# A change to a kernel

A Trainium2 kernel in raw Bass. Each change is traced through the code before it is run; then its result is given, and at the end why.

## The inputs

From the reference program:

~~~python
kernel_name = 'mk_hybrid_d2_jaxref_r8_7d5246'
~~~

The reference program's inputs, by name, type and shape:

~~~text
L0_attn_a_x: float32 [1, 1024, 256]
L0_attn_a_Wq: float32 [256, 256]
L0_attn_a_Wk: float32 [256, 256]
L0_attn_a_Wv: float32 [256, 256]
L0_attn_a_Wo: float32 [256, 256]
L0_attn_b_w_in: float32 [1024, 256]
L0_attn_b_w_out: float32 [256, 512]
L0_attn_b_conv_w: float32 [512, 1, 4]
L0_attn_b_conv_b: float32 [512]
L0_attn_b_D: float32 [512]
L0_ffn_w12: float32 [8, 256, 256]
L0_ffn_w3: float32 [8, 256, 128]
L0_ffn_router_w: float32 [8, 256]
L0_ffn_expert_bias: float32 [8]
L0_ffn_sw1: float32 [1024, 256]
L0_ffn_sw2: float32 [1024, 256]
L0_ffn_sw3: float32 [256, 1024]
L1_attn_a_A_log: float32 [256, 16]
L1_attn_a_D: float32 [256]
L1_attn_a_x_proj_w: float32 [160, 256]
L1_attn_a_dt_proj_w: float32 [256, 128]
L1_attn_a_dt_proj_b: float32 [256]
L1_attn_b_Wq: float32 [256, 4096]
L1_attn_b_Wk: float32 [256, 512]
L1_attn_b_Wv: float32 [256, 512]
L1_attn_b_Wo: float32 [4096, 256]
L1_attn_b_q_norm_w: float32 [128]
L1_attn_b_k_norm_w: float32 [128]
L1_ffn_gate_w: float32 [16, 256]
L1_ffn_wg: float32 [16, 256, 128]
L1_ffn_wu: float32 [16, 256, 128]
L1_ffn_wd: float32 [16, 128, 256]
~~~

## The kernel

This version passes the check below. Parts that the changes do not touch are left out, as marked.

~~~python
from contextlib import ExitStack
import concourse.bass as bass
from concourse import mybir
F32 = mybir.dt.float32
F32R = mybir.dt.float32r
BF16 = mybir.dt.bfloat16
ALU = mybir.AluOpType
ACT = mybir.ActivationFunctionType
AX = mybir.AxisListType.X
P = 128
T, D = 1024, 256
NT = T // P
DC = D // P
HALF = 512
# ... lines 15 to 17 left out
class Steps:
    def __init__(self, eng, sem):
        self.eng, self.sem, self.n = eng, sem, 0
    def then(self, ins):
        self.n += 1
        ins.then_inc(self.sem, 1)
        self.eng.wait_ge(self.sem, self.n)
class Sems:
# ... lines 26 to 29 left out
    def __call__(self, name):
        self.all.append(self.nc.alloc_semaphore(f"{self.tag}_{name}"))
# ... lines 32 to 35 left out
class Core:
    def __init__(self, nc, ctx):
        def sb(name, shape, dt=F32):
            return ctx.enter_context(nc.sbuf_tensor(name, shape, dt))
        self.nc = nc
        self.x = sb("stream", [P, NT, D])
        self.xnT = sb("xnT", [P, DC, T])
        self.xnT_high = sb("xnT_high", [P, DC, T], F32R)
        self.xnT_low = sb("xnT_low", [P, DC, T], F32R)
        self.ident = sb("ident", [P, P])
        self.zeros = sb("zeros", [P, HALF], BF16)
        self.minus_half = sb("minus_half", [P, NT])
        self.acc = ctx.enter_context(nc.psum_tensor("acc", [P, 4, HALF], F32))
        self.aux = ctx.enter_context(nc.psum_tensor("aux", [P, 4, HALF], F32))
def start(i):
    return isinstance(i, int) and i == 0
def pipeline(eng, steps, stages, body, done=0, lead=None):
# ... lines 53 to 70 left out
        sem = ctx.enter_context(Sems(nc, "start"))
# ... lines 72 to 86 left out
class Norm:
    def __init__(self, nc, core, ctx, sem, tag, whole=True):
        def sb(name, shape, dt=F32):
            return ctx.enter_context(nc.sbuf_tensor(f"{tag}_{name}", shape, dt))
        self.core = core
# ... lines 92 to 105 left out
    def vector(self, dve):
# ... lines 107 to 113 left out
        def scale(q):
# ... lines 115 to 118 left out
        def low(q):
# ... lines 120 to 130 left out
    def gpsimd(self, pool):
        for q in range(NT // 2):
            two = slice(2 * q, 2 * q + 2)
# ... lines 134 to 158 left out
def ffn_layer(nc, core, tag, up_dram, down_dram, router_dram, bias_dram, comb_dram, shared):
    routed = E - shared
    UP = DC * 2 * P
    SLOTS = 4
    with ExitStack() as ctx:
        def sb(name, shape, dt=F32):
            return ctx.enter_context(nc.sbuf_tensor(f"{tag}_{name}", shape, dt))
        sem = ctx.enter_context(Sems(nc, tag))
# ... lines 167 to 172 left out
        weighted = sb("weighted", [P, SLOTS, HALF])
        high = sb("high", [P, SLOTS, HALF], F32R)
        low = sb("low", [P, SLOTS, HALF], F32R)
# ... lines 176 to 208 left out
        small = sem("small")
        added = sem("added")
        acc, aux = core.acc, core.aux
# ... lines 212 to 243 left out
        def _(pool):
# ... lines 245 to 251 left out
            def weigh(i, j):
                pool.wait_ge(comb_in[j // 2 % 2], 32 * i + 16 * (j // 4) + 16)
                pool.wait_ge(hidden_ready, 8 * i + j + 1)
                if not (start(i) and j < SLOTS):
                    pool.wait_ge(low_ready, 8 * i + j - SLOTS + 1)
                pool.tensor_tensor(weighted[:, j % SLOTS], hidden[:, j % SLOTS],
                                   comb_all[:, j // 2 % 2, j % 2 * HALF:(j % 2 + 1) * HALF], ALU.mult).then_inc(weighted_ready, 1)
# ... lines 259 to 296 left out
        def _(dve):
# ... lines 298 to 315 left out
            wide = [P, NT, routed]
# ... lines 317 to 359 left out
        def _(pe):
# ... lines 361 to 403 left out
            for q in range(4):
                pe.matmul(acc[:, q, :], core.zeros[:, 0:P], core.zeros[:, :], start=True, stop=True,
                          skip_group_check=True)
            pipeline(pe, 2 * E, [(0, up), (SLOTS, down)], 8, 3, 2 * SLOTS)
HEADS, KV, HD = 32, 4, 128
GQ = HEADS // KV
# ... lines 410 to 412 left out
def gqa_layer(nc, core, wq_dram, wkv_dram, wo_dram, norm_w_dram, cos_dram, sin_dram):
    with ExitStack() as ctx:
        def sb(name, shape, dt=F32):
            return ctx.enter_context(nc.sbuf_tensor(f"gqa_{name}", shape, dt))
        sem = ctx.enter_context(Sems(nc, "gqa"))
# ... lines 418 to 422 left out
        wo = sb("wo", [P, 4, D])
# ... lines 424 to 438 left out
        probsT = sb("probsT", [P, 4, T])
        neg_max = sb("neg_max", [P, 16])
        bias = sb("bias", [P, 16])
        row_sum = sb("row_sum", [P, 16])
# ... lines 443 to 470 left out
        wo_in = [sem("wo_in0"), sem("wo_in1")]
# ... lines 472 to 485 left out
        exp_done = sem("exp_done")
# ... lines 487 to 489 left out
        chunk_turned = sem("chunk_turned")
# ... lines 491 to 494 left out
        wo_done = sem("wo_done")
        added = sem("added")
        acc, aux = core.acc, core.aux
# ... lines 498 to 500 left out
        def wide(j):
# ... lines 502 to 504 left out
        def flat(ap):
            return ap.rearrange("p a b -> p (a b)")
# ... lines 507 to 521 left out
        def steady(eng, stages, done=0):
# ... lines 523 to 594 left out
        def _(act):
# ... lines 596 to 612 left out
            def split(i, j):
                if j % NT == 0:
# ... lines 615 to 619 left out
                    act.activation(w_q_high[:, s, :], w_q[:, s, :], ACT.Copy).then_inc(w_q_high_ready, 1)
# ... lines 621 to 628 left out
            def exp(i, j):
                act.wait_ge(bias_ready, 32 * i + j + 1)
                act.activation(probs[:, j % 4, 0:width(j)], scores(j), ACT.Exp, bias=bias[:, j % 16:j % 16 + 1],
                               scale=q_scale[:, j // NT % 2, tile_of(j):tile_of(j) + 1],
                               accum_out=row_sum[:, j % 16:j % 16 + 1]).then_inc(exp_done, 1)
            def scale_wide(i, j):
                if wide(j):
                    act.wait_ge(inv_ready, 32 * i + j + 1)
                    act.activation(probs[:, j % 4, 0:width(j)], probs[:, j % 4, 0:width(j)], ACT.Copy,
                                   scale=row_inv[:, j % 16:j % 16 + 1]).then_inc(wide_scaled, 1)
            def copy_first(i, j):
                for c, (bank, a, b, scalar) in enumerate(turns(j)):
                    if scalar:
                        act.wait_ge(chunk_turned, 48 * i + 3 * (j // 2) + 2)
                        act.activation(probsT[:, j % 4, a:b], aux[:, bank, 0:b - a], ACT.Copy).then_inc(first_copied, 1)
            def copy_oT(i, j):
                if j % NT >= NT - 2:
                    c = j % NT - (NT - 2)
                    act.wait_ge(pv_done, 32 * i + j + 1)
                    if not (start(i) and j < 4 * NT):
                        act.wait_ge(wo_done, NT * (2 * i + j // (2 * NT)) - NT)
                    act.activation(oT[:, j // NT % 4, c * HALF:(c + 1) * HALF], aux[:, 2 + c, :], ACT.Copy).then_inc(oT_copied, 1)
            steady(act, [(4, squares), (TURN, copy_first), (12, exp), (13, scale_wide), (WEIGH + 1, copy_oT), (0, split)])
        @block.vector
        def _(dve):
# ... lines 654 to 659 left out
            for kind in range(2):
                if kind == 1:
                    dve.wait_ge(tables_ready, 3)
                dve.tensor_scalar(cos_w[kind], core.xnT[:, 0, :], norm_w[:, kind:kind + 1], None, ALU.mult).then_inc(tables_ready, 1)
                dve.tensor_scalar(sin_w[kind][0:64, :], core.xnT[0:64, 1, :], norm_w[0:64, kind:kind + 1], None, ALU.mult).then_inc(tables_ready, 1)
                dve.tensor_scalar(sin_w[kind][64:128, :], core.xnT[64:128, 1, :], norm_w[64:128, kind:kind + 1], -1.0,
                                  ALU.mult, ALU.mult).then_inc(tables_ready, 1)
            dve.wait_ge(tables_ready, 6)
            def rotate(src, cols, kind, straight_out, turned_out, done):
                dve.tensor_tensor(straight_out, src, cos_w[kind][:, cols], ALU.mult)
                dve.tensor_tensor(turned_out[0:64], src[64:128], sin_w[kind][64:128, cols], ALU.mult)
                dve.tensor_tensor(turned_out[64:128], src[0:64], sin_w[kind][0:64, cols], ALU.mult).then_inc(done, 1)
# ... lines 672 to 676 left out
            for n in range(KV + 2):
                if n < KV:
                    dve.wait_ge(k_squared, NT * n + NT)
                    dve.tensor_scalar(k_scale[:, n, :], k_scale[:, n, :], 1.0 / HD, RMS_EPS, ALU.mult, ALU.add).then_inc(k_mean_ready, 1)
                if 1 <= n < KV + 1:
# ... lines 682 to 684 left out
                    dve.tensor_tensor(k_tokens[:, g], k_tokens[:, g], k_scale[:, g, :].unsqueeze(2).to_broadcast([P, NT, HD]),
                                      ALU.mult).then_inc(k_normed, 1)
# ... lines 687 to 696 left out
            def mean_square(i, j):
                if j % NT == 5:
                    h = 4 * i + j // NT
                    dve.wait_ge(square_sum, h + 1)
                    dve.tensor_scalar(mean_sq[:, j // NT % 2, :], acc[:, 0, 0:NT], RMS_EPS * HD, None, ALU.add).then_inc(mean_ready, 1)
            def row_max(i, j):
# ... lines 703 to 708 left out
                dve.tensor_tensor(bias[:, j % 16:j % 16 + 1], neg_max[:, j % 16:j % 16 + 1],
                                  q_scale[:, j // NT % 2, tile_of(j):tile_of(j) + 1], ALU.mult).then_inc(bias_ready, 1)
            def normalise(i, j):
                n = 32 * i + j
                dve.wait_ge(exp_done, n + 1)
                dve.reciprocal(row_inv[:, j % 16:j % 16 + 1], row_sum[:, j % 16:j % 16 + 1]).then_inc(inv_ready, 1)
                if not wide(j):
                    dve.wait_ge(inv_ready, n + 1)
                    dve.tensor_scalar(probs[:, j % 4, 0:width(j)], probs[:, j % 4, 0:width(j)], row_inv[:, j % 16:j % 16 + 1],
                                      None, ALU.mult).then_inc(narrow_scaled, 1)
# ... lines 719 to 728 left out
            def copy_rest(i, j):
                for c, (bank, a, b, scalar) in enumerate(turns(j)):
                    if not scalar:
                        dve.wait_ge(chunk_turned, 48 * i + 3 * (j // 2) + (3 if wide(j) else 1))
                        dve.tensor_copy(probsT[:, j % 4, a:b], aux[:, bank, 0:b - a]).then_inc(rest_copied, 1)
            def add(i, j):
                t = wo_tile(i, j)
                if t is not None:
                    dve.wait_ge(wo_done, wo_index(i, j) + 1)
                    dve.tensor_tensor(core.x[:, t, :], core.x[:, t, :], acc[:, 3, 0:D], ALU.add).then_inc(added, 1)
# ... lines 739 to 747 left out
        def _(pe):
# ... lines 749 to 781 left out
            def project(i, j):
# ... lines 783 to 787 left out
                if c == 0:
                    pe.wait_ge(w_q_low_ready, h + 1)
                    if not (start(i) and j < OUT + NT):
                        pe.wait_ge(added, wo_index(i, j - OUT + 3) + 1)
# ... lines 792 to 795 left out
                for k in range(DC):
                    for m, (a, b) in enumerate(three(w_q_high[:, s, k * HD:(k + 1) * HD], w_q_low[:, s, k * HD:(k + 1) * HD],
                                                     core.xnT_high[:, k, c * HALF:(c + 1) * HALF], core.xnT_low[:, k, c * HALF:(c + 1) * HALF])):
                        last = pe.matmul(acc[:, 3, :], a, b, start=k + m == 0, stop=(k, m) == (DC - 1, 2))
                last.then_inc(projected, 1)
            def sum_squares(i, j):
                if j % NT == 5:
                    pe.wait_ge(squared, 2 * (4 * i + j // NT) + 2)
                    if not (start(i) and j < NT):
                        pe.wait_ge(exp_done, 32 * i + j - 8)
# ... lines 806 to 809 left out
            def score(i, j):
# ... lines 811 to 819 left out
                else:
                    pe.wait_ge(exp_done, n - 1)
                if j % NT == 6:
                    pe.wait_ge(mean_ready, upto(4 * i + j // NT + 2, HEADS))
                for a in range(0, width(j), HALF):
                    b = min(width(j), a + HALF)
# ... lines 826 to 829 left out
            def turn(i, j):
                pair = 16 * i + j // 2
                first = start(i) and j < 2
                pe.wait_ge(wide_scaled if wide(j) else narrow_scaled, pair + 1)
                if first and not wide(j):
                    pe.wait_ge(k_roped, 2 * KV)
                for c, (bank, a, b, scalar) in enumerate(turns(j)):
                    if not first:
                        if not wide(j):
                            pe.wait_ge(first_copied, pair)
                        elif c == 0:
                            pe.wait_ge(rest_copied, 2 * pair)
                    if wide(j) and c == 1:
                        pe.wait_ge(rest_copied, 2 * pair + 1)
                    for s in range(a // P, b // P):
                        last = pe.transpose(aux[:, bank, s % 4 * P:(s % 4 + 1) * P],
                                            probs[:, j % 4, s * P:(s + 1) * P], core.ident[:, :])
                    last.then_inc(chunk_turned, 1)
            def weigh(i, j):
                t = tile_of(j)
                g = j // NT % KV
                pair = 16 * i + j // 2
                if j % NT < 2 and not (start(i) and j < NT):
                    pe.wait_ge(oT_copied, 2 * (4 * i + j // NT) - 1 + j % NT)
                if wide(j):
                    pe.wait_ge(first_copied, pair + 1)
                    pe.wait_ge(rest_copied, 2 * pair + 2)
                else:
                    pe.wait_ge(rest_copied, 2 * pair + 1)
                for s in range(t + 1):
                    last = pe.matmul(aux[:, 2 + t // 4, t % 4 * P:(t % 4 + 1) * P], v[:, g, s, :], probsT[:, j % 4, s * P:(s + 1) * P],
                                     start=(s == 0), stop=(s == t))
                last.then_inc(pv_done, 1)
            def out(i, j):
# ... lines 864 to 868 left out
                if t == 0:
                    pe.wait_ge(wo_in[p % 2], 32 * (i + p // 2) + 32)
# ... lines 871 to 873 left out
                if not (start(i) and wo_index(i, j) == 0):
                    pe.wait_ge(added, wo_index(i, j))
                for m in range(2):
                    slot = 2 * (p % 2) + m
                    last = pe.matmul(acc[:, 3, 0:D], oT[:, slot, t * P:(t + 1) * P], wo[:, slot, :], start=m == 0, stop=m == 1)
                last.then_inc(wo_done, 1)
            steady(pe, [(4, project), (4, sum_squares), (12, score), (OUT, out), (TURN, turn), (WEIGH, weigh)])
            for t in range(4):
                out(STEPS // 32, t)
H0, HD0 = 16, 16
PAIRS = H0 // 2
STACK = 3 * HD0
UNITS = 12
def masked_attention_layer(nc, core, wq_dram, wk_dram, wv_dram, wo_dram):
    SCALE = 1.0 / T ** 0.5
# ... lines 889 to 926 stand in the diff
        sem = ctx.enter_context(Sems(nc, "mat"))
        norm = Norm(nc, core, ctx, sem, "mat", whole=False)
        w = sb("w", [P, DC, 3 * D])
        w_high = sb("w_high", [P, DC, 3 * D], F32R)
        w_low = sb("w_low", [P, DC, 3 * D], F32R)
        wo = sb("wo", [P, DC, D])
        ones = sb("ones", [P, P])
        after = sb("after", [P, P])
# ... lines 935 to 938 left out
        masked_keys = sb("masked_keys", [P, NT])
        v = sb("v", [P, NT, D])
        v_now = sb("v_now", [P, H0, NT, HD0 + 1])
        v_later = sb("v_later", [P, NT, D])
        v_masked = sb("v_masked", [P, NT, D])
        high = sb("high", [P, 4, T], F32R)
        low = sb("low", [P, 4, T], F32R)
        qk = sb("qk", [P, PAIRS, 2, T], F32R)
        neg_max = sb("neg_max", [P, 2, 2, UNITS])
        bound = sb("bound", [P, H0, NT], F32R)
        row = sb("row", [2 * NT, 2, P], F32R)
        weight = sb("weight", [P, NT, H0])
# ... lines 951 to 959 stand in the diff
        w_low_ready = sem("w_low_ready")
        wo_in = sem("wo_in")
        ones_in = sem("ones_in")
        v_done = sem("v_done")
        v_ready = sem("v_ready")
# ... lines 965 to 967 left out
        v_masked_ready = sem("v_masked_ready")
# ... lines 969 to 971 left out
        qk_in = [sem(f"qk_in{p}") for p in range(PAIRS)]
# ... lines 973 to 975 left out
        bound_ready = sem("bound_ready")
        row_turned = sem("row_turned")
        row_ready = sem("row_ready")
        row_in = [sem("row_in0"), sem("row_in1")]
        key_scored = sem("key_scored")
        exp_done = sem("exp_done")
        weighed = sem("weighed")
# ... lines 983 to 996 stand in the diff
        def slot(kind, n):
            return slots[place[kind, n] % 3]
        def flat(ap):
            return ap.rearrange("p a b -> p (a b)")
        def query_unit(n):
            t, c = q_units()[n % UNITS]
            return n // UNITS, t, c, c * HALF, min((t + 1) * P, (c + 1) * HALF)
        def key_unit(n):
            b, c = k_units()[n % UNITS]
            return n // UNITS, b, c, max(b * P, c * HALF), (c + 1) * HALF
        block = ctx.enter_context(nc.Block())
        @block.sync
        def _(sp):
            for n, w_dram in enumerate((wq_dram, wk_dram, wv_dram)):
                sp.dma_start(w[:, :, n * D:(n + 1) * D], w_dram).then_inc(w_in, 16)
            sp.dma_start(wo[:, :, :], wo_dram).then_inc(wo_in, 16)
            sp.wait_ge(made, 1)
            for g in range(2):
                sp.dma_start(qk[64 * g + STACK:64 * g + STACK + 1, :, 1, :].bitcast(F32),
                             outT_head[0:1, :].unsqueeze(1).to_broadcast([1, PAIRS, T])).then_inc(ones_in, 16)
            def rows(p, side, r):
                return [qk[64 * g + r * HD0:64 * g + (r + 1) * HD0, p, side, :].bitcast(F32) for g in range(2)]
            for p in range(PAIRS):
                sp.wait_ge(low_ready, 2 if p < PAIRS // 2 else 4)
                half = p // 4
                for side, parts in ((0, (high, high, low)), (1, (high, low, high))):
                    for r, part in enumerate(parts):
                        for g in range(2):
                            a = (2 * (p % 4) + g) * HD0
                            sp.dma_start(rows(p, side, r)[g], part[a:a + HD0, 2 * side + half, :].bitcast(F32)).then_inc(qk_in[p], 16)
            for p in range(PAIRS):
                sp.wait_ge(row_ready, p + 1)
                for g in range(2):
                    sp.dma_start(qk[64 * g + STACK:64 * g + STACK + 1, p, 0, :].rearrange("a (t q) -> a t q", t=NT).bitcast(F32),
                                 row[g * NT:(g + 1) * NT, p % 2, :].bitcast(F32)).then_inc(row_in[p % 2], 16)
        @block.gpsimd
        def _(pool):
            pool.memset(outT_head[0:1, :], 1.0).then_inc(made, 1)
# ... lines 1035 to 1041 left out
            pool.iota(masked_keys[:, :], [[-P, NT]], base=T - 1, channel_multiplier=-1,
                      allow_small_or_imprecise_dtypes=True).then_inc(made, 1)
            pool.memset(v_now[:, :, :, HD0:HD0 + 1], 1.0).then_inc(made, 1)
            pool.wait_ge(made, 9)
            for g in range(2):
                rows = slice(64 * g, 64 * g + 64)
# ... lines 1048 to 1058 left out
            pool.affine_select(out=after[:, :], in_=after[:, :], compare_op=ALU.is_ge, fill=1.0,
                               base=0, pattern=[[1, P]], channel_multiplier=-1).then_inc(made, 1)
            pool.memset(v_later[:, NT - 1, :], 0.0).then_inc(later_ready, 1)
            pool.wait_ge(v_ready, 4)
            for t in range(NT - 2, -1, -1):
                pool.wait_ge(later_ready, NT - 1 - t)
# ... lines 1065 to 1075 stand in the diff
            for k in range(DC):
                act.activation(w_high[:, k, :], w[:, k, :], ACT.Copy).then_inc(w_high_ready, 1)
            norm.scalar(act)
            for n, m in enumerate(HALVES):
                act.wait_ge(projected, n + 1)
                act.activation(high[:, m, :], flat(acc[:, 2 * (n % 2):2 * (n % 2) + 2, :]), ACT.Copy).then_inc(high_ready, 1)
            for q in range(4):
                act.wait_ge(v_done, q + 1)
                act.activation(v[:, 2 * q:2 * q + 2, :], aux[:, q, :].rearrange("p (t d) -> p t d", t=2), ACT.Copy).then_inc(v_ready, 1)
            for kind, n in steps:
                if kind == "masked":
                    for q in (3 - 2 * n, 2 - 2 * n):
                        act.wait_ge(v_masked_done, 4 - q)
                        act.activation(v_masked[:, 2 * q:2 * q + 2, :], aux[:, 2 + q % 2, :].rearrange("p (t d) -> p t d", t=2),
                                       ACT.Copy).then_inc(v_masked_ready, 1)
                if kind == "row":
                    act.wait_ge(row_turned, n + 1)
                    if n >= 2:
                        act.wait_ge(row_in[n % 2], 32 * (n // 2))
                    act.activation(row[:, n % 2, :], slot("row", n)[0:2 * NT, 0, 0:P], ACT.Copy).then_inc(row_ready, 1)
# ... lines 1096 to 1126 stand in the diff
            for k in range(DC):
                dve.wait_ge(w_high_ready, k + 1)
                dve.tensor_tensor(w_low[:, k, :], w[:, k, :], w_high[:, k, :].bitcast(F32), ALU.subtract).then_inc(w_low_ready, 1)
            for n, m in enumerate(HALVES):
                dve.wait_ge(high_ready, n + 1)
# ... lines 1132 to 1138 stand in the diff
                                  negate=True).then_inc(max_ready, 1)
                if n % UNITS == UNITS - 1:
                    least = neg_max[:, p % 2, :, :]
                    dve.wait_ge(max_ready, n + 1)
                    dve.tensor_tensor(least[:, :, 4:8], least[:, :, 4:8], least[:, :, 8:12], ALU.min).then_inc(halves_met, 1)
# ... lines 1144 to 1169 stand in the diff
            pe.wait_ge(norm.low_ready, NT // 2)
            pe.wait_ge(w_low_ready, DC)
            for n, m in enumerate(HALVES):
                if n >= 2:
                    pe.wait_ge(low_ready, n - 1)
                for h in range(2):
                    for k in range(DC):
                        cols = slice(m * P, (m + 1) * P)
                        tokens = slice(h * HALF, (h + 1) * HALF)
# ... lines 1179 to 1182 left out
            for t in range(NT):
                for k in range(DC):
                    tokens = slice(t * P, (t + 1) * P)
                    for c, (a, b) in enumerate(three(core.xnT_high[:, k, tokens], core.xnT_low[:, k, tokens],
                                                     w_high[:, k, 2 * D:], w_low[:, k, 2 * D:])):
                        last = pe.matmul(aux[:, t // 2, t % 2 * D:(t % 2 + 1) * D], a, b, start=k + c == 0, stop=(k, c) == (DC - 1, 2))
# ... lines 1189 to 1193 left out
            def free(kind, n):
                i = place[kind, n]
                if i < 3:
                    return
                was, m = slotted[i - 3]
                if was == "query":
                    pe.wait_ge(max_ready, m + 1)
                elif was == "key":
# ... lines 1202 to 1209 stand in the diff
                        rows = slice(64 * g, 64 * g + 64)
                        last = pe.matmul(s[:, g, at:at + P], pick[rows, j, :], mask[rows, j, :], start=False, stop=j == 1)
                return last
            def query(n):
                p, t, c, a, z = query_unit(n)
                free("query", n)
                if n % UNITS == 0:
                    pe.wait_ge(qk_in[p], 32 * LOADS)
                s = slot("query", n)
                masked = c == t // 4
                for g in range(2):
                    rows = slice(64 * g, 64 * g + STACK)
# ... lines 1222 to 1226 left out
            def turn_row(n):
                free("row", n)
                pe.wait_ge(bound_ready, n + 1)
                pe.transpose(slot("row", n)[0:2 * NT, 0, 0:P],
                             bound[:, 2 * n:2 * n + 2, :].bitcast(F32).rearrange("p h t -> p (h t)"),
                             core.ident[:, :]).then_inc(row_turned, 1)
            def key(n):
                p, b, c, lo, hi = key_unit(n)
                free("key", n)
                if n == 0:
                    pe.wait_ge(ones_in, 32)
                if n % UNITS == 0:
                    pe.wait_ge(row_in[p % 2], 32 * (p // 2) + 32)
                s = slot("key", n)
                masked = c == b // 4
                for g in range(2):
                    rows = slice(64 * g, 64 * g + STACK + 1)
                    last = pe.matmul(s[:, g, 0:hi - lo], qk[rows, p, 1, b * P:(b + 1) * P], qk[rows, p, 0, lo:hi],
                                     start=True, stop=not masked)
# ... lines 1246 to 1273 stand in the diff
                    if n == 1 and t % 2:
                        pe.wait_ge(v_masked_ready, 1 if t == 3 else 2)
                    out_t = aux[:, 2 + t // 2 % 2, t % 2 * D:(t % 2 + 1) * D]
                    pe.matmul(out_t, after[:, :], v[:, t, :], start=True, stop=False)
                    last = pe.matmul(out_t, ones[:, :], v_later[:, t, :], start=False, stop=True)
                    if t % 2 == 0:
                        last.then_inc(v_masked_done, 1)
            for kind, n in steps:
                if kind == "query":
                    query(n)
                elif kind == "masked":
                    sum_masked(n)
                elif kind == "row":
                    turn_row(n)
                elif kind == "key":
# ... lines 1289 to 1311 stand in the diff
def conv_layer(nc, core, in_dram, out_dram, channel_dram):
    with ExitStack() as ctx:
        def sb(name, shape, dt=F32):
            return ctx.enter_context(nc.sbuf_tensor(f"conv_{name}", shape, dt))
        sem = ctx.enter_context(Sems(nc, "conv"))
# ... lines 1317 to 1320 left out
        w_out = sb("w_out", [P, NC, D])
# ... lines 1322 to 1341 left out
        added = sem("added")
        acc, aux = core.acc, core.aux
# ... lines 1344 to 1354 left out
        def _(act):
            norm.scalar(act)
            act.wait_ge(w_in_in, 16)
            for f in range(NC):
                act.activation(w_in_high[:, f], w_in[:, f], ACT.Copy).then_inc(w_high_ready, 1)
            for f in range(NC + 1):
                if f < NC:
# ... lines 1362 to 1364 left out
                    act.activation(xi[:, f % 2, TAPS - 1:], aux[:, 0:2, :].rearrange("p a b -> p (a b)"),
                                   ACT.Copy).then_inc(xi_ready, 1)
# ... lines 1367 to 1369 left out
                    act.activation(gate[:, f % 2], aux[:, 2:4, :].rearrange("p a b -> p (a b)"),
# ... lines 1371 to 1377 left out
        def _(dve):
# ... lines 1379 to 1384 left out
            for f in range(NC + 1):
                if f < NC:
# ... lines 1387 to 1389 left out
                    dve.tensor_scalar(conv[:, f % 2], xi[:, f % 2, 0:T], channel[:, f, 0:1], None, ALU.mult).then_inc(tap, 1)
                    for k in range(1, TAPS):
                        dve.wait_ge(tap, (TAPS - 1) * f + k)
                        dve.scalar_tensor_tensor(conv[:, f % 2], xi[:, f % 2, k:k + T], channel[:, f, k:k + 1],
                                                 conv[:, f % 2], ALU.mult, ALU.add).then_inc(tap if k < TAPS - 1 else conv_ready, 1)
                if f >= 1:
# ... lines 1396 to 1400 left out
                    dve.scalar_tensor_tensor(hidden[:, r % 2], conv[:, r % 2], channel[:, r, TAPS + 1:TAPS + 2],
                                             gate[:, r % 2], ALU.mult, ALU.mult).then_inc(hidden_ready, 1)
            dve.wait_ge(out_done, NC)
            for q in range(4):
                dve.tensor_tensor(core.x[:, 2 * q:2 * q + 2, :], core.x[:, 2 * q:2 * q + 2, :],
                                  acc[:, q, :].rearrange("p (t d) -> p t d", t=2), ALU.add).then_inc(added, 1)
        @block.tensor
        def _(pe):
# ... lines 1409 to 1413 left out
            for f in range(NC + 2):
                if f < NC:
                    pe.wait_ge(w_low_ready, f + 1)
                    for w, done, read in ((0, xi_done, xi_ready), (1, gate_done, gate_ready)):
# ... lines 1418 to 1425 left out
                        last.then_inc(done, 1)
# ... lines 1427 to 1434 left out
def scan_layer(nc, core, in_dram, bc_dram, dt_dram, channel_dram, a_log_dram):
    with ExitStack() as ctx:
        def sb(name, shape, dt=F32):
            return ctx.enter_context(nc.sbuf_tensor(f"scan_{name}", shape, dt))
        sem = ctx.enter_context(Sems(nc, "scan"))
# ... lines 1440 to 1447 left out
        low = sb("low", [P, T])
# ... lines 1449 to 1482 left out
        summed = sem("summed")
        y_ready = sem("y_ready")
        y_turned = sem("y_turned")
        added = sem("added")
        acc, aux = core.acc, core.aux
# ... lines 1488 to 1495 left out
        def _(pool):
# ... lines 1497 to 1507 left out
            for k in range(DC):
                pool.wait_ge(delta_ready, k + 1)
                pool.tensor_tensor(du[:, k], delta[:, k], core.xnT[:, k], ALU.mult).then_inc(du_ready, 1)
            pool.wait_ge(du_ready, DC)
            def multiply(i, j):
# ... lines 1513 to 1516 left out
                for k in range(DC):
                    pool.tensor_tensor(dbu[:, 2 * (j % 2) + k], du[:, k], b_all[:, j % 4], ALU.mult).then_inc(dbu_ready, 1)
            pipeline(pool, STATE, [(0, multiply)], 4, lead=8)
        @block.scalar
        def _(act):
            norm.scalar(act)
            act.wait_ge(low_done, 1)
            act.activation(low[:, :], acc[:, 0:2, :].rearrange("p a b -> p (a b)"), ACT.Copy).then_inc(low_ready, 1)
            act.wait_ge(channel_in, 32)
            act.activation(a[:, :, :], a[:, :, :], ACT.Exp).then_inc(a_ready, 1)
# ... lines 1527 to 1530 left out
            for k in range(DC):
                act.wait_ge(abs_ready, k + 1)
                act.activation(z[:, k], z[:, k], ACT.Exp, scale=-1.0).then_inc(soft, 1)
# ... lines 1534 to 1538 left out
            def copy_b(i, j):
# ... lines 1540 to 1543 left out
                act.activation(b_all[:, j % 4], aux[:, 0:2, :].rearrange("p a b -> p (a b)"), ACT.Copy).then_inc(b_ready, 1)
            def make_decay(i, j):
# ... lines 1546 to 1548 left out
                for k in range(DC):
                    act.activation(decay[:, 2 * (j % 2) + k], delta[:, k], ACT.Exp,
                                   scale=a[:, k, bass.ds(n, 1)]).then_inc(decay_ready, 1)
            pipeline(act, STATE, [(0, copy_b), (1, make_decay)], 4, lead=8)
        @block.vector
        def _(dve):
            norm.vector(dve)
            dve.wait_ge(a_ready, 1)
            dve.tensor_scalar(a[:, :, :], a[:, :, :], -1.0, None, ALU.mult).then_inc(a_ready, 1)
# ... lines 1558 to 1567 left out
            for k in range(DC):
                dve.wait_ge(abs_ready, k + 1)
                dve.tensor_scalar(delta[:, k], acc[:, 2 * k:2 * k + 2, :].rearrange("p a b -> p (a b)"),
                                  channel[:, k, 0:1], 0.0, ALU.add, ALU.max).then_inc(relu_ready, 1)
            for k in range(DC):
                dve.wait_ge(log_ready, k + 1)
                dve.wait_ge(relu_ready, k + 1)
                dve.tensor_tensor(delta[:, k], delta[:, k], z[:, k], ALU.add).then_inc(delta_ready, 1)
            def scan(i, j):
                n = 4 * i + j
                c_all = aux[:, 2:4, :].rearrange("p a b -> p (a b)")
                for k in range(DC):
# ... lines 1580 to 1584 left out
                    dve.tensor_tensor_scan(h[:, m], decay[:, m], dbu[:, m], 0.0, ALU.mult, ALU.add).then_inc(h_ready, 1)
# ... lines 1586 to 1603 left out
        def _(pe):
# ... lines 1605 to 1607 left out
            def project(out, w, rhs, chunks):
# ... lines 1609 to 1662 left out
        core = Core(nc, ctx)
# ... lines 1664 to 1673 left out
def layouts(inputs):
# ... lines 1675 to 1705 left out
    heads = [GQ * (n % KV) + n // KV for n in range(HEADS)]
# ... lines 1707 to 1727 left out
~~~

## The check

Each version is built for the chip and then run in the instruction-level simulator with its race detector on. The run must end, and the outputs must be finite and agree with the reference within bounds. A version can fail by a data race, a semaphore race, a deadlock, NaN or inf, wrong values, a read of memory that it has not written, or a refusal by the build. The simulator fills memory that was never written with NaN and refuses most reads of bytes that still belong to an earlier tile.

## Change 1, to the kernel above

~~~diff
--- before.py
+++ after.py
@@ -889,38 +889,40 @@
     HALVES = (0, 2, 1, 3)
     LOADS = 6
     LAG = 6
-    RING = 8
+    RING = 6
+    AFTER = 2
     def q_units():
         return [(t, c) for t in (7, 0, 6, 1, 5, 2, 4, 3) for c in range(1 + t // 4)]
     def k_units():
         return [(b, c) for b in range(NT) for c in range(b // 4, 2)]
     def order():
-        steps, queries, keys = [], PAIRS * UNITS, PAIRS * UNITS
-        def key_unit(n):
-            if n < 0 or n >= keys:
-                return
-            steps.append(("key", n))
-            if n % 4 == 1 and n >= 5:
-                steps.append(("weigh", n // 4 - 1))
-            if n % 24 == 3 and n >= 24:
-                steps.append(("out", n // 24 - 1))
-        for n in range(queries):
-            steps.append(("query", n))
+        steps, units = [], PAIRS * UNITS
+        for n in range(units + UNITS + LAG + AFTER):
+            if n < units:
+                steps.append(("query", n))
             if n in (3, 7):
                 steps.append(("masked", n // 4))
-            if n % UNITS == 2 and n >= UNITS:
+            if n >= UNITS and n % UNITS == 2 and n // UNITS <= PAIRS:
                 steps.append(("row", n // UNITS - 1))
-            key_unit(n - UNITS - LAG)
-        done = queries - UNITS - LAG
-        for n in range(done, keys):
-            key_unit(n)
-            if n == done + 1:
-                steps.append(("row", PAIRS - 1))
-        steps.append(("weigh", keys // 4 - 1))
-        steps.append(("out", keys // 24 - 1))
-        return steps
+            key = n - UNITS - LAG
+            if 0 <= key < units:
+                steps.append(("key", key))
+            weigh = key - AFTER
+            if weigh >= 0:
+                steps.append(("weigh", weigh))
+                if weigh % 24 in (19, 23):
+                    steps.append(("save", 2 * (weigh // 24) + (weigh % 24) // 23))
+                if weigh % 24 == 3 and weigh >= 24:
+                    steps.append(("turn", weigh // 24 - 1))
+                if weigh % 24 == 4 and weigh >= 24:
+                    steps.append(("out", weigh // 24 - 1))
+            if n == units + 3:
+                steps.append(("chunk", 0))
+            if n in (units + 6, units + 8):
+                steps.append(("project", (n - units) // 2 - 3))
+        return steps + [("turn", 3), ("out", 3)]
     steps = order()
-    slotted = [x for x in steps if x[0] in ("query", "key", "row", "out")]
+    slotted = [x for x in steps if x[0] in ("query", "key", "row", "turn", "chunk", "project")]
     with ExitStack() as ctx:
         def sb(name, shape, dt=F32):
             return ctx.enter_context(nc.sbuf_tensor(f"mat_{name}", shape, dt))
@@ -951,9 +953,16 @@
         outT_head = sb("outT_head", [P, T])
         out = sb("out", [P, NT, H0, HD0 + 1])
         outT = norm.xn[:, :, :].rearrange("p t d -> p (t d)").rearrange("p (k t) -> p k t", k=DC)
+        def heads(group):
+            return slice(4 * group, 4 * group + 4)
+        def by_head(ap, group):
+            return ap[:, :, 4 * HD0 * group:4 * HD0 * (group + 1)].rearrange("p t (h d) -> p t h d", d=HD0)
+        ring = [core.xnT[:, 0, :], core.xnT[:, 1, :]]
+        for m in HALVES[:2]:
+            ring += [high[:, m, :].bitcast(F32), low[:, m, :].bitcast(F32)]
         def probsT(n):
             n = n % RING
-            return (high if n < 4 else low)[:, n % 4, :].bitcast(F32).rearrange("p (h t) -> p h t", h=2)
+            return ring[n].rearrange("p (h t) -> p h t", h=2)
         made = sem("made")
         w_in = sem("w_in")
         w_high_ready = sem("w_high_ready")
@@ -983,14 +992,21 @@
         outT_copied = sem("outT_copied")
         out_turned = sem("out_turned")
         out_copied = sem("out_copied")
+        weight_cut = sem("weight_cut")
         weight_ready = sem("weight_ready")
-        weighted = sem("weighted")
-        small = sem("small")
+        masked_weighed = sem("masked_weighed")
+        denominator = sem("denominator")
+        inverse_ready = sem("inverse_ready")
+        summed = sem("summed")
         out_ready = sem("out_ready")
-        outT_turned = sem("outT_turned")
-        outT_ready = sem("outT_ready")
+        chunk_turned = sem("chunk_turned")
+        chunk_ready = sem("chunk_ready")
+        front_ready = sem("front_ready")
+        back_ready = sem("back_ready")
+        projected_out = sem("projected_out")
+        added = sem("added")
         wo_done = sem("wo_done")
-        added = sem("added")
+        last_added = sem("last_added")
         acc, aux = core.acc, core.aux
         slots = [acc[:, 0:2, :], acc[:, 2:4, :], aux[:, 0:2, :]]
         place = {x: i for i, x in enumerate(slotted)}
@@ -1065,11 +1081,26 @@
                 pool.tensor_tensor(v_later[:, t, :], v_later[:, t + 1, :], v[:, t + 1, :], ALU.add).then_inc(later_ready, 1)
             for t in range(NT):
                 pool.tensor_copy(v_now[:, :, t, 0:HD0], v[:, t, :].rearrange("p (h d) -> p h d", d=HD0)).then_inc(v_now_ready, 1)
-            pool.wait_ge(weight_ready, 2)
-            for q in range(4):
-                v_m = v_masked[:, 2 * q:2 * q + 2, :].rearrange("p t (h d) -> p t h d", d=HD0)
-                pool.tensor_tensor(v_m, v_m, weight[:, 2 * q:2 * q + 2, :].unsqueeze(3).to_broadcast([P, 2, H0, HD0]),
-                                   ALU.mult).then_inc(weighted, 1)
+            pool.wait_ge(v_masked_ready, 4)
+            for g in range(4):
+                cut = weight[:, :, heads(g)]
+                pool.wait_ge(bound_ready, 2 * g + 2)
+                pool.tensor_scalar(cut, bound[:, heads(g), :].bitcast(F32).rearrange("p h t -> p t h"), 0.0, None, ALU.min).then_inc(weight_cut, 1)
+                pool.wait_ge(weight_ready, g + 1)
+                pool.tensor_tensor(by_head(v_masked, g), by_head(v_masked, g), cut.unsqueeze(3).to_broadcast([P, NT, 4, HD0]),
+                                   ALU.mult).then_inc(masked_weighed, 1)
+                pool.wait_ge(masked_weighed, 2 * g + 1)
+                pool.tensor_tensor(cut, cut, masked_keys[:, :].unsqueeze(2).to_broadcast([P, NT, 4]), ALU.mult).then_inc(masked_weighed, 1)
+                if g == 3:
+                    break
+                pool.wait_ge(out_copied, g + 1)
+                pool.wait_ge(masked_weighed, 2 * g + 2)
+                pool.tensor_tensor(cut, cut, out[:, :, heads(g), HD0:HD0 + 1].rearrange("p t h a -> p t (h a)"), ALU.add).then_inc(denominator, 1)
+                pool.tensor_tensor(by_head(v_masked, g), by_head(v_masked, g), out[:, :, heads(g), 0:HD0], ALU.add).then_inc(summed, 1)
+                pool.wait_ge(summed, g + 1)
+                pool.wait_ge(inverse_ready, g + 1)
+                pool.tensor_tensor(by_head(v_masked, g), by_head(v_masked, g), cut.unsqueeze(3).to_broadcast([P, NT, 4, HD0]),
+                                   ALU.mult).then_inc(out_ready, 1)
         @block.scalar
         def _(act):
             act.wait_ge(w_in, 48)
@@ -1096,31 +1127,31 @@
                 if kind == "key":
                     p, b, c, lo, hi = key_unit(n)
                     act.wait_ge(key_scored, n + 1)
-                    if n < RING:
-                        for m in range(PAIRS):
+                    if n >= RING:
+                        act.wait_ge(weighed, n - RING + 1)
+                    elif n >= 2:
+                        for m in range(PAIRS // 2):
                             act.wait_ge(qk_in[m], 32 * LOADS)
-                    else:
-                        act.wait_ge(weighed, n - RING + 1)
                     act.activation(probsT(n)[:, :, 0:hi - lo], slot("key", n)[:, :, 0:hi - lo], ACT.Exp, scale=SCALE).then_inc(exp_done, 1)
-                    if n == PAIRS * UNITS - 6:
-                        act.wait_ge(weight_ready, 1)
-                        act.activation(weight[:, :, :], weight[:, :, :], ACT.Exp, scale=SCALE).then_inc(weight_ready, 1)
+                    if n % 24 == 21:
+                        g = n // 24
+                        act.wait_ge(weight_cut, g + 1)
+                        act.activation(weight[:, :, heads(g)], weight[:, :, heads(g)], ACT.Exp, scale=SCALE).then_inc(weight_ready, 1)
+                if kind == "save":
+                    c = n % 2
+                    act.wait_ge(weighed, 24 * (n // 2) + (24 if c else 20))
+                    if n == 0:
+                        act.wait_ge(ones_in, 32)
+                    if n >= 2:
+                        act.wait_ge(out_turned, n // 2)
+                    act.activation(outT_head[:, c * HALF:(c + 1) * HALF], aux[:, 2 + c, :], ACT.Copy).then_inc(outT_copied, 1)
                 if kind == "out":
-                    for c in range(2):
-                        act.wait_ge(weighed, 24 * n + 24)
-                        if n == 0:
-                            act.wait_ge(ones_in, 32)
-                        else:
-                            act.wait_ge(out_turned, n)
-                        act.activation(outT_head[:, c * HALF:(c + 1) * HALF], aux[:, 2 + c, :], ACT.Copy).then_inc(outT_copied, 1)
                     act.wait_ge(out_turned, n + 1)
-                    act.activation(out[:, :, 4 * n:4 * n + 4, :],
-                                   flat(slot("out", n)).rearrange("p (t h d) -> p t h d", t=NT, h=4)[:, :, :, 0:HD0 + 1],
+                    act.activation(out[:, :, heads(n), :],
+                                   flat(slot("turn", n)).rearrange("p (t h d) -> p t h d", t=NT, h=4)[:, :, :, 0:HD0 + 1],
                                    ACT.Copy).then_inc(out_copied, 1)
-            for q in range(4):
-                act.wait_ge(outT_turned, q + 1)
-                act.activation(outT[:, :, 2 * q * P:(2 * q + 2) * P],
-                               acc[:, q, :].rearrange("p (k t) -> p k t", k=DC), ACT.Copy).then_inc(outT_ready, 1)
+            act.wait_ge(chunk_turned, 2)
+            act.activation(outT[:, 1, 0:HALF], acc[:, 0, :], ACT.Copy).then_inc(front_ready, 1)
         @block.vector
         def _(dve):
             norm.vector(dve)
@@ -1132,7 +1163,12 @@
                 dve.tensor_tensor(low[:, m, :], flat(acc[:, 2 * (n % 2):2 * (n % 2) + 2, :]), high[:, m, :].bitcast(F32),
                                   ALU.subtract).then_inc(low_ready, 1)
             dve.wait_ge(made, 17)
+            def inverse(g):
+                dve.wait_ge(denominator, g + 1)
+                dve.reciprocal(weight[:, :, heads(g)], weight[:, :, heads(g)]).then_inc(inverse_ready, 1)
             for n in range(PAIRS * UNITS):
+                if n in (57, 81):
+                    inverse((n - 57) // 24)
                 p, t, c, a, z = query_unit(n)
                 dve.wait_ge(query_scored, n + 1)
                 dve.tensor_reduce(neg_max[:, p % 2, :, t + 4 * c], slot("query", n)[:, :, 0:z - a], AX, ALU.max,
@@ -1144,26 +1180,34 @@
                     dve.wait_ge(halves_met, p + 1)
                     dve.tensor_tensor(bound[:, 2 * p:2 * p + 2, :], least[:, :, 0:8],
                                       top[:, :].unsqueeze(1).to_broadcast([P, 2, NT]), ALU.min).then_inc(bound_ready, 1)
-            s = Steps(dve, small)
-            dve.wait_ge(bound_ready, PAIRS)
-            dve.tensor_scalar(weight[:, :, :], bound[:, :, :].bitcast(F32).rearrange("p h t -> p t h"), 0.0, None, ALU.min).then_inc(weight_ready, 1)
-            dve.wait_ge(weight_ready, 2)
-            wide = [P, NT, H0]
-            row_sum = out[:, :, :, HD0:HD0 + 1].rearrange("p t h a -> p t (h a)")
-            dve.wait_ge(weighted, 4)
-            s.then(dve.tensor_tensor(weight[:, :, :], weight[:, :, :], masked_keys[:, :].unsqueeze(2).to_broadcast(wide), ALU.mult))
-            dve.wait_ge(out_copied, H0 // 4)
-            s.then(dve.tensor_tensor(weight[:, :, :], row_sum, weight[:, :, :], ALU.add))
-            s.then(dve.reciprocal(weight[:, :, :], weight[:, :, :]))
+            inverse(2)
+            dve.wait_ge(chunk_turned, 1)
+            dve.tensor_copy(outT[:, 0, :], flat(slot("chunk", 0))).then_inc(chunk_ready, 1)
+            for j in range(2):
+                dve.wait_ge(projected_out, j + 1)
+                tiles = slice(4 * j, 4 * j + 4)
+                dve.tensor_tensor(core.x[:, tiles, :], core.x[:, tiles, :],
+                                  flat(slot("project", j)).rearrange("p (t d) -> p t d", d=D), ALU.add).then_inc(added, 1)
+            cut = weight[:, :, heads(3)]
+            dve.wait_ge(masked_weighed, 8)
+            dve.wait_ge(out_copied, 4)
+            dve.tensor_tensor(cut, cut, out[:, :, heads(3), HD0:HD0 + 1].rearrange("p t h a -> p t (h a)"), ALU.add).then_inc(denominator, 1)
+            dve.tensor_tensor(by_head(v_masked, 3), by_head(v_masked, 3), out[:, :, heads(3), 0:HD0], ALU.add).then_inc(summed, 1)
+            dve.wait_ge(denominator, 4)
+            dve.reciprocal(cut, cut).then_inc(inverse_ready, 1)
+            dve.wait_ge(inverse_ready, 4)
+            dve.wait_ge(summed, 4)
             for q in range(4):
                 two = slice(2 * q, 2 * q + 2)
-                v_m = v_masked[:, two, :].rearrange("p t (h d) -> p t h d", d=HD0)
-                s.then(dve.tensor_tensor(v_m, v_m, out[:, two, :, 0:HD0], ALU.add))
-                dve.tensor_tensor(v_m, v_m, weight[:, two, :].unsqueeze(3).to_broadcast([P, 2, H0, HD0]),
-                                  ALU.mult).then_inc(out_ready, 1)
-            for t in range(NT):
-                dve.wait_ge(wo_done, t + 1)
-                dve.tensor_tensor(core.x[:, t, :], core.x[:, t, :], aux[:, t % 4, 0:D], ALU.add).then_inc(added, 1)
+                v_m = by_head(v_masked, 3)[:, two]
+                dve.tensor_tensor(v_m, v_m, cut[:, two].unsqueeze(3).to_broadcast([P, 2, 4, HD0]), ALU.mult).then_inc(out_ready, 1)
+            dve.wait_ge(chunk_turned, 3)
+            dve.tensor_copy(outT[:, 1, HALF:], acc[:, 1, :]).then_inc(back_ready, 1)
+            for q in range(4):
+                two = slice(2 * q, 2 * q + 2)
+                dve.wait_ge(wo_done, q + 1)
+                dve.tensor_tensor(core.x[:, two, :], core.x[:, two, :], aux[:, q, :].rearrange("p (t d) -> p t d", d=D),
+                                  ALU.add).then_inc(last_added, 1)
         @block.tensor
         def _(pe):
             norm.tensor(pe)
@@ -1202,8 +1246,12 @@
                     pe.wait_ge(exp_done, m + 1)
                 elif was == "row":
                     pe.wait_ge(row_ready, m + 1)
+                elif was == "turn":
+                    pe.wait_ge(out_copied, m + 1)
+                elif was == "chunk":
+                    pe.wait_ge(chunk_ready, m + 1)
                 else:
-                    pe.wait_ge(out_copied, m + 1)
+                    pe.wait_ge(added, m + 1)
             def add_mask(s, at, mask):
                 for j in range(2):
                     for g in range(2):
@@ -1246,28 +1294,41 @@
                 if masked:
                     last = add_mask(s, 0, below_k)
                 last.then_inc(key_scored, 1)
-            def weigh(batch):
-                if batch == 0:
+            def weigh(n):
+                if n == 0:
                     pe.wait_ge(v_masked_ready, 4)
                     pe.wait_ge(v_now_ready, NT)
                     for c in range(2):
                         pe.matmul(aux[:, 2 + c, :], core.zeros[:, 0:P], core.zeros[:, :], start=True, stop=True)
-                pe.wait_ge(exp_done, 4 * batch + 4)
-                for n in range(4 * batch, 4 * batch + 4):
-                    p, b, c, lo, hi = key_unit(n)
-                    if n % UNITS == 0 and p >= 2:
-                        pe.wait_ge(outT_copied, 2 * (p // 2))
-                    for g in range(2):
-                        q = 32 * (2 * (p % 2) + g)
-                        last = pe.matmul(aux[q:q + HD0 + 1, 2 + c, lo - c * HALF:hi - c * HALF], v_now[:, 2 * p + g, b, :],
-                                         probsT(n)[:, g, 0:hi - lo], start=b == 0, stop=b == 4 * c + 3, skip_group_check=True)
-                    last.then_inc(weighed, 1)
+                p, b, c, lo, hi = key_unit(n)
+                if n % 24 < 2 and n >= 24:
+                    pe.wait_ge(outT_copied, 2 * (n // 24) - 1 + c)
+                pe.wait_ge(exp_done, n + 1)
+                for g in range(2):
+                    q = 32 * (2 * (p % 2) + g)
+                    last = pe.matmul(aux[q:q + HD0 + 1, 2 + c, lo - c * HALF:hi - c * HALF], v_now[:, 2 * p + g, b, :],
+                                     probsT(n)[:, g, 0:hi - lo], start=b == 0, stop=b == 4 * c + 3, skip_group_check=True)
+                last.then_inc(weighed, 1)
             def turn_out(n):
-                free("out", n)
+                free("turn", n)
                 pe.wait_ge(outT_copied, 2 * n + 2)
                 for t in range(NT):
-                    last = pe.transpose(flat(slot("out", n))[:, t * P:(t + 1) * P], outT_head[:, t * P:(t + 1) * P], core.ident[:, :])
+                    last = pe.transpose(flat(slot("turn", n))[:, t * P:(t + 1) * P], outT_head[:, t * P:(t + 1) * P], core.ident[:, :])
                 last.then_inc(out_turned, 1)
+            def turn_chunk():
+                free("chunk", 0)
+                pe.wait_ge(out_ready, 2)
+                for t in range(NT):
+                    last = pe.transpose(flat(slot("chunk", 0))[:, t * P:(t + 1) * P], v_masked[:, t, 0:P], core.ident[:, :])
+                last.then_inc(chunk_turned, 1)
+            def project_out(j):
+                free("project", j)
+                pe.wait_ge(wo_in, 16)
+                pe.wait_ge(chunk_ready, 1)
+                for t in range(4 * j, 4 * j + 4):
+                    last = pe.matmul(flat(slot("project", j))[:, t % 4 * D:(t % 4 + 1) * D], outT[:, 0, t * P:(t + 1) * P], wo[:, 0, :],
+                                     start=True, stop=True)
+                last.then_inc(projected_out, 1)
             def sum_masked(n):
                 for t in range(7 - 4 * n, 3 - 4 * n, -1):
                     pe.wait_ge(later_ready, NT - t)
@@ -1289,23 +1350,21 @@
                     key(n)
                 elif kind == "weigh":
                     weigh(n)
-                else:
+                elif kind == "turn":
                     turn_out(n)
-            pe.wait_ge(wo_in, 16)
-            for q in range(NT // 2):
-                pe.wait_ge(out_ready, q + 1)
+                elif kind == "chunk":
+                    turn_chunk()
+                elif kind == "project":
+                    project_out(n)
+            for h in range(2):
+                pe.wait_ge(out_ready, 5 + 2 * h)
+                for t in range(4 * h, 4 * h + 4):
+                    last = pe.transpose(acc[:, h, t % 4 * P:(t % 4 + 1) * P], v_masked[:, t, P:], core.ident[:, :])
+                last.then_inc(chunk_turned, 1)
+            for q in range(4):
+                pe.wait_ge(front_ready if q < 2 else back_ready, 1)
                 for t in (2 * q, 2 * q + 1):
-                    for k in range(DC):
-                        last = pe.transpose(acc[:, q, (2 * k + t % 2) * P:(2 * k + t % 2 + 1) * P],
-                                            v_masked[:, t, k * P:(k + 1) * P], core.ident[:, :])
-                last.then_inc(outT_turned, 1)
-            for t in range(NT):
-                pe.wait_ge(outT_ready, t // 2 + 1)
-                if t >= 4:
-                    pe.wait_ge(added, t - 3)
-                for k in range(DC):
-                    last = pe.matmul(aux[:, t % 4, 0:D], outT[:, k, t * P:(t + 1) * P], wo[:, k, :],
-                                     start=(k == 0), stop=(k == DC - 1))
+                    last = pe.matmul(aux[:, q, t % 2 * D:(t % 2 + 1) * D], outT[:, 1, t * P:(t + 1) * P], wo[:, 1, :], start=True, stop=True)
                 last.then_inc(wo_done, 1)
 INNER, TAPS = 512, 4
 NC = INNER // P
~~~

### Trace

1. The hunks, in order.
 - Order: RING 8→6, AFTER=2; `order()` is rebuilt with per-unit "weigh", and "save", "turn", "out", "chunk", "project"; `slotted` drops "out" and gains "turn", "chunk", "project".
 - Buffers: `probsT` now lies in `core.xnT` (2) and in high/low of halves 0 and 2 (4); `heads` and `by_head` are helpers.
 - Semaphores: weight_cut, masked_weighed, denominator, inverse_ready, summed, chunk_*, front/back_ready, projected_out, added, last_added.
 - Pool: per-group weight and v_masked arithmetic.
 - Act: exp waits, weight exp at n%24==21, save, out, front copy.
 - Vector: `inverse`, chunk copy, projected add, group 3 finish, last add.
 - Tensor: `free`, per-unit `weigh`, `turn_out`, `turn_chunk`, `project_out`, tail.

2. Order run by hand. units=96, so n runs 0..(96+12+6+2-1)=115. key=n-18 covers 0..95 and weigh=n-20 covers 0..95. Rows come at n=14,26,...,98 for indices 0..7 (n//12≤8 holds at 98). Saves follow weigh 19 (index 2g) and 23 (2g+1). Turn g-1 follows weigh 24g+3, out follows 24g+4; turn 3 and out 3 come last. Chunk 0 is at n=99, projects 0 and 1 at n=102 and 104. The count is consistent.

3. Does save at weigh 19 hold all of column half c=0? `k_units` lists b=0..3 with c=0,1, then b=4..7 with c=1 only: 12 units, c=0 at indices 0,2,4,6. In the second pair of a group these are 12+6=18; index 19 is c=1, b=3. So half 0 is final after weigh 18, and act waits `weighed >= 24g+20`. Half 1 ends at 23 and waits 24g+24. That closes.

4. Overwrite of aux 2+c by the next group: weigh 24g has c=0 and waits `outT_copied >= 2g-1`, the (2g-1)th save being half 0 of group g-1. Weigh 24g+1 has c=1 and waits 2g. Correct. PSUM collision: save 0 reads aux bank 2 during weighs 20..23, whose units are b=4..7, c=1, hence bank 3. No bank 2 write until weigh 24, which waits. Good.
 The zero matmul writes banks 2,3 at weigh 0, after `v_masked_ready >= 4`. `start=b == 0` clears a quadrant's bits over its bank; each pair and g uses its own quadrant, and b=0 covers lo=c*HALF, the whole half. Unit 1 (b=0,c=1) starts bank 3. Good.

5. Act order of saves. In `steps`, save 2g follows weigh 24g+19, which follows key 24g+21. Act waits for weighed, which PE issues just before. PE's weigh 24g+19 needs exp_done 24g+20, already emitted by act at key 24g+19. No cycle. Weigh n+24 needs the save, which comes earlier in the list.

6. Key 24g+21 makes act wait `weight_cut >= g+1`. Pool group g needs `bound_ready >= 2g+2`, from DVE after query unit 24g+23, long before. For g≥1 Pool must first finish group g-1, which waits out_copied >= g, and inverse_ready >= g. Out g-1 sits after weigh 24g+4, that is n=24g+24; key 24g+21 is at n=24g+39. The `inverse` calls sit before query 57 and 81: inverse(0) needs denominator 1, which needs out_copied 1 from out 0 at n=48 (weigh 28). Does out 0 depend on query 57? Its step precedes n=57, and PE, act and DVE all follow list order. inverse(1) at query 81 needs out 1 at weigh 52, n=72. inverse(2) after all queries needs out 2 at weigh 76, n=96. DVE's later work is chunk at n=99. Rows at n=98 need bound_ready 8, after query 95, emitted before `inverse(2)`. Group g also needs weight_ready g+1, from act at key 24g+21 (n=24g+39), before out g at n=24g+48. No cycle.

7. Slot rotation. Slots go by place mod 3 and `free` names every user kind. Query waits max_ready, key exp_done, row row_ready, turn out_copied, chunk chunk_ready, project added. Turn g at n=24g+47 and out at 24g+48: the slot is reused 3 slotted entries later. At n=47 the list runs query 47, key 29, weigh 27, turn 0; n=48: query 48, key 30, weigh 28, out 0; n=49: query 49 reuses turn's slot, after out 0 in the list. Good. At n=95, turn 2; n=96: no query, key 78, weigh 76, out 2; key 79 at n=97, row 7 at n=98, key 80. Fine.
 Chunk at n=99: on DVE, chunk is copied after inverse(2). The slot is reused by the third slotted entry after, about n=102, waiting chunk_ready. Does chunk block anything out of order? `turn_chunk` waits `out_ready >= 2`: Pool group 1 needs out_copied 2 and inverse_ready 2, given by inverse(1) before query 81. Closed.
 Project 0 at n=102 waits chunk_ready 1; DVE's copy first needs inverse(2): denominator 3 from Pool group 2: out_copied 3 (n=96), weight_ready 3 at key 69 (n=87). Fine.

8. Chunk contents. `v_masked[:, t, 0:P]` is heads 0..7, groups 0 and 1, 64 columns each, both normalised by out_ready 2. The chunk PSUM extent is 8*128=1024 floats, two banks. Each transpose is 128 wide inside a bank. Project writes 4*256=1024, two per bank, each start/stop alone; a start clears bits, not data. Correct.

9. Does PE's v_masked read overlap Pool's group 2 writes? Those are columns 128..191, disjoint. `outT` aliases `norm.xn`, whose readers ended in the norm stage; DVE's write to outT[:,0] follows chunk_turned, well after PE's norm transposes that produced the projections.

10. Ring reuse: is `core.xnT` dead? Units 0 and 1 write xnT[:,0] and xnT[:,1] with no qk wait. PE reads xnT_high/low. Norm's low step runs on DVE or another engine, and `pe.wait_ge(norm.low_ready, NT // 2)` precedes the projections; act's key exp waits key_scored, from PE after that. Ordered, provided xnT_low is made from xnT or PSUM before low_ready, as the name says; the Norm lines are left out. Do other engines reach xnT in this layer? Printed lines show none.

11. Units 2..5 write high/low at m=0 and m=2. `HALVES[:2]` is (0,2): part index `2*side+half` with half=0, so pairs p<4 read indices 0 and 2. Act waits `qk_in[0..3] >= 192`, LOADS=6 issues per side? Loops give 2 sides×3 parts×2 g=12 DMAs of 16 =192=32*6. Good. PE and DVE reads of high/low: DVE `low` subtract reads high and writes low before the DMAs through low_ready ≥2; the DMA wait carries it. Pairs 4..7 read indices 1 and 3, untouched. Could half-0 pairs' DMAs stall behind exps? They wait low_ready only.

12. Ring distance: key n with RING=6 waits weighed n-5, i.e. weigh n-6. Weigh n-6 precedes key n in the list by AFTER=2. Good. probsT is [P,2,512] in 1024 floats.

13. Pool hazards within group g. The cut multiply by masked_keys follows `masked_weighed >= 2g+1`, so v_masked's read of cut is done. Denominator add waits 2g+2. inverse overwrites cut after denominator. Final multiply waits summed and inverse_ready. The `summed` add writes v_masked after masked_weighed 2g+2 and both earlier ops complete in increments seen. Does act exp on weight wait weight_cut, and Pool then waits weight_ready: yes. Different groups' columns of weight never overlap.
 Is a Pool `tensor_scalar` with ALU.min, F32R bitcast input, legal? SBUF only; this elementwise work on GpSimd is likely admissible: the Trainium skill's engine page bars PSUM, though it does not name `ALU.min`. Shapes: bound[:,4,NT] rearranged to p t h matches cut [P,NT,4]. Four-dim patterns [P,8,4,16] match.
 Does any semaphore see two incrementers? out_ready: Pool 1..3, then DVE 4..7, and DVE's come after inverse_ready 4. Are Pool's increments ordered before DVE's? DVE waits `masked_weighed >= 8`, which Pool issues after group 2's out_ready multiply. Pool issue order is not completion across cores, but instruction completion on that FIFO queue precedes the later one, and group 3's pass `pool.wait_ge(weight_ready, 4)` lies between. PE waits 2 (Pool only) and 5, 7.

14. Other two-engine counters. denominator: Pool 1..3, DVE 4 after masked_weighed 8; DVE had waited 3. summed: Pool 3, DVE 4, likewise. inverse_ready: all DVE. chunk_turned: PE only; act waits 2, DVE 1 and 3. masked_weighed all Pool.
 Is DVE's wait `summed >= 4` met only by its own? Pool's third was seen by Pool's `wait summed 3` before masked_weighed 7. Closed.

15. Tail. PE waits out_ready 5 for h=0: q=0,1 give 4,5, tiles 0..3; 7 gives tiles 4..7. Heads 8..15 need groups 2 (out_ready 3) and 3. Transposes write acc bank 0 then 1. Earlier users of acc 0:2: any slot user? Yes: the last are keys' exp, row 7's copy and the chunk copy. DVE's out_ready follows out_copied 4, which on act follows every exp, and the chunk copy and `added` 1,2 precede on DVE. Good.
 Bank 0 is read by act `acc[:, 0, :]`, bank 1 by DVE. Out matmuls write aux q. aux 2,3 were read by saves 6,7, which precede out_copied 4; aux 0,1 by slot users, covered. `front_ready` covers tokens 0..511 for q=0,1; back for q=2,3; DVE adds after back copy while PE proceeds. q=2 waits back_ready, not needing adds. No cycle.

16. `core.x`: DVE adds project (wo rows chunk 0), then chunk 1 to the same tiles. Between them many DVE waits; the last add waits wo_done, but a race detector could ask for DVE's own completion. Slot `free` waits on `added` if reused: after project 1 at n=104, project slots are reused by keys at n≥105, so PE waits added 2 and wo_done carries it. Closed.

17. outT_head: save g≥1 waits `out_turned >= n//2`, the previous turn done. Turn g-1 follows weigh 24g+3, before save 2g. The ones_in wait protects row 0. Rows of outT_head outside 17-row groups come from the zero matmul, finite. `out` reads [.., 0:17] from 32-wide blocks: t stride 128, h stride 32. Right.

18. Left over: the wait for the last adds ahead of the next layer is at the block's end. Riskiest is act's unwaited write to `core.xnT`; the printed lines show no earlier access to it in this layer. No fault was met; the forecast is a pass, with residual doubt over the unprinted Norm.

Verdict before the run: it passes the check (chance of passing: 77 in 100).

### Result

The version passed the check. It also gave the right result on a Trainium2 chip.

## Why change 1 passed

A near version deadlocked:

~~~text
DeadlockException: Deadlock detected!
simulate(): machine quiescent with 57 timeline(s) still parked — deadlock:
  core 0 I-1851: parked on SemWait { wait: SyncWait { sync_type: semaphore, id: 141, ant_name: Some("mat_exp_done"), wait_mode: sem_ge_imm, wait_value: Some(34), wait_reg: None }, receive_overhead_ns: 29 }
  core 0 I-216: parked on Se
~~~

From that version to this one:

~~~diff
--- before.py
+++ after.py
@@ -1134,5 +1134,5 @@
                             act.wait_ge(qk_in[m], 32 * LOADS)
                     act.activation(probsT(n)[:, :, 0:hi - lo], slot("key", n)[:, :, 0:hi - lo], ACT.Exp, scale=SCALE).then_inc(exp_done, 1)
-                    if n % 24 == 8:
+                    if n % 24 == 21:
                         g = n // 24
                         act.wait_ge(weight_cut, g + 1)
~~~

The tight place is where the Scalar engine waits for Pool in mid-stream. `act.wait_ge(weight_cut, g + 1)` needs Pool's group g. For g of 1 or more, Pool must first finish group g-1, which ends behind `pool.wait_ge(inverse_ready, g)` in effect. Vector gives those counts in `if n in (57, 81)`, and the third after its query loop.

With `if n % 24 == 21:` the waits that depend on an inverse fall at keys 45, 69 and 93, steps 63, 87 and 111. By then queries 57 and 81, and finally all 96, are issued, and `out` 0, 1 and 2 stand at steps 48, 72 and 96.

The near version used `== 8`. At key 32, step 50, Scalar has given 33 exps and waits for weight_cut 2. Pool waits for inverse_ready 1, which Vector gives only after query 56. PE reaches query 53, whose slot held key 33, and `free` waits for exp_done 34. That is the value in the message; the parked instruction is likely this wait. Vector stops at query 53, so the ring closes. The rule, that each engine stops at its first unmet wait, comes from the code's in-order streams and the message.

The trace in hindsight. The forecast was right. Step 6 decided it: it lists the chain and places key 24g+21 at step 24g+39, but never sets 63 against query 57, so its "No cycle" is true with the decisive comparison missing.

Step 12 is false in "precedes key n in the list by AFTER=2": weigh n-6 stands at step n+14 and key n at n+18, four steps, RING minus AFTER.

Step 18 named the `core.xnT` write as riskiest; the run beside this one broke at the weight wait instead. Steps 9 and 10 rested on left-out Norm lines; the pass settles that doubt for the simulator, and the separate chip run gave the right result.

To carry over. When a wait is placed inside a software-pipelined loop, follow its producer through every engine to the loop trip that releases it, and check that this trip is issued before the waiting engine's stall blocks the slots it needs.
